# Middle unit's causal mask moved from GpSimd to VectorE, with a second mask table in PSUM and its own semaphore

A Trainium2 kernel in raw Bass, reviewed for correctness before it was run.

## The reference

~~~python
import numpy as np
import jax
import jax.numpy as jnp
def _softmax(x, axis=-1):
    return jax.nn.softmax(x, axis=axis)
def _gelu(x):
    return jax.nn.gelu(x, approximate=True)
def _silu(x):
    return jax.nn.silu(x)
def _sigmoid(x):
    return jax.nn.sigmoid(x)
def _layernorm(x, axis=-1, eps=1e-05):
    m = jnp.mean(x, axis=axis, keepdims=True)
    v = jnp.var(x, axis=axis, keepdims=True)
    return (x - m) / jnp.sqrt(v + eps)
def _scatter_add(tgt, idx, src, axis=0):
    return tgt.at[idx].add(src)
def _segment_sum(src, seg, n):
    return jax.ops.segment_sum(src, seg, n)
kernel_name = 'mk_seq_preln_d1_jaxref_r8_34f60e'
def setup_inputs(seed: int=0):
    np.random.seed(seed)
    _w = jnp.asarray
    def _L0_attn_setup():
        import jax, jax.numpy as jnp
        import numpy as np
        EPS = 1e-05
        NUM_HEADS = 16
        FEATURE_DIM = 16
        CHUNK = 64
        def _phi(x):
            f = x.shape[-1]
            return (x[..., :, None] * x[..., None, :]).reshape(*x.shape[:-1], f * f)
        key = jax.random.key(seed)
        ks = jax.random.split(key, 5)
        b, l, d = (4, 256, 128)
        h, f = (NUM_HEADS, FEATURE_DIM)
        hd = d // h
        scale = 0.02
        return {'hidden_states': jax.random.normal(ks[0], (b, l, d), jnp.float32), 'Wq': jax.random.normal(ks[1], (d, h * f), jnp.float32) * scale, 'Wk': jax.random.normal(ks[2], (d, h * f), jnp.float32) * scale, 'Wv': jax.random.normal(ks[3], (d, h * hd), jnp.float32) * scale, 'Wo': jax.random.normal(ks[4], (h * hd, d), jnp.float32) * scale}
    _L0_attn_in = _L0_attn_setup()
    def _L0_ffn_setup():
        import jax, jax.numpy as jnp
        import numpy as np
        B, S, D, E, K = (4, 256, 128, 8, 2)
        H = 4 * D
        key = jax.random.key(seed)
        ks = jax.random.split(key, 4)
        sc = lambda n: 1.0 / np.sqrt(n)
        return {'x': jax.random.normal(ks[0], (B, S, D), jnp.float32), 'gate_w': jax.random.normal(ks[1], (D, E), jnp.float32) * sc(D), 'gate_b': jnp.zeros((E,), jnp.float32), 'w1': jax.random.normal(ks[2], (E, D, H), jnp.float32) * sc(D), 'b1': jnp.zeros((E, H), jnp.float32), 'w2': jax.random.normal(ks[3], (E, H, D), jnp.float32) * sc(H), 'b2': jnp.zeros((E, D), jnp.float32)}
    _L0_ffn_in = _L0_ffn_setup()
    _d = {'L0_attn_hidden_states': _L0_attn_in['hidden_states'], 'L0_attn_Wq': _L0_attn_in['Wq'], 'L0_attn_Wk': _L0_attn_in['Wk'], 'L0_attn_Wv': _L0_attn_in['Wv'], 'L0_attn_Wo': _L0_attn_in['Wo'], 'L0_ffn_gate_w': _L0_ffn_in['gate_w'], 'L0_ffn_gate_b': _L0_ffn_in['gate_b'], 'L0_ffn_w1': _L0_ffn_in['w1'], 'L0_ffn_b1': _L0_ffn_in['b1'], 'L0_ffn_w2': _L0_ffn_in['w2'], 'L0_ffn_b2': _L0_ffn_in['b2']}
    _x0 = _d['L0_attn_hidden_states']
    _d['L0_attn_hidden_states'] = jax.random.normal(jax.random.fold_in(jax.random.key(seed), 1), (16, 256, 128), dtype=_x0.dtype)
    del _x0
    return _d
def reference(L0_attn_hidden_states, L0_attn_Wq, L0_attn_Wk, L0_attn_Wv, L0_attn_Wo, L0_ffn_gate_w, L0_ffn_gate_b, L0_ffn_w1, L0_ffn_b1, L0_ffn_w2, L0_ffn_b2):
    def _L0_attn_ref(hidden_states, Wq, Wk, Wv, Wo):
        import jax, jax.numpy as jnp
        import numpy as np
        EPS = 1e-05
        NUM_HEADS = 16
        FEATURE_DIM = 16
        CHUNK = 64
        def _phi(x):
            f = x.shape[-1]
            return (x[..., :, None] * x[..., None, :]).reshape(*x.shape[:-1], f * f)
        b, l, d = hidden_states.shape
        h, f = (NUM_HEADS, FEATURE_DIM)
        hd = d // h
        q = (hidden_states @ Wq).reshape(b, l, h, f).transpose(0, 2, 1, 3)
        k = (hidden_states @ Wk).reshape(b, l, h, f).transpose(0, 2, 1, 3)
        v = (hidden_states @ Wv).reshape(b, l, h, hd).transpose(0, 2, 1, 3)
        q = q * f ** (-0.5)
        n = l // CHUNK
        qc = q.reshape(b, h, n, CHUNK, f)
        kc = k.reshape(b, h, n, CHUNK, f)
        vc = v.reshape(b, h, n, CHUNK, hd)
        phi_q = _phi(qc)
        phi_k = _phi(kc)
        mask = jnp.tril(jnp.ones((CHUNK, CHUNK), dtype=q.dtype))
        def step(carry, inp):
            S, z = carry
            pq, pk, qi, ki, vi = inp
            inter_o = jnp.einsum('bhcf,bhfd->bhcd', pq, S)
            inter_z = jnp.einsum('bhcf,bhf->bhc', pq, z)
            A = jnp.einsum('bhcf,bhsf->bhcs', qi, ki) ** 2 * mask
            intra_o = jnp.einsum('bhcs,bhsd->bhcd', A, vi)
            intra_z = A.sum(-1)
            o = (inter_o + intra_o) / (inter_z + intra_z + EPS)[..., None]
            S = S + jnp.einsum('bhcf,bhcd->bhfd', pk, vi)
            z = z + pk.sum(2)
            return ((S, z), o)
        f2 = f * f
        S0 = jnp.zeros((b, h, f2, hd), q.dtype)
        z0 = jnp.zeros((b, h, f2), q.dtype)
        xs = (jnp.moveaxis(phi_q, 2, 0), jnp.moveaxis(phi_k, 2, 0), jnp.moveaxis(qc, 2, 0), jnp.moveaxis(kc, 2, 0), jnp.moveaxis(vc, 2, 0))
        _, o = jax.lax.scan(step, (S0, z0), xs)
        o = jnp.moveaxis(o, 0, 2).reshape(b, h, l, hd)
        o = o.transpose(0, 2, 1, 3).reshape(b, l, h * hd)
        return o @ Wo
    def _L0_ffn_ref(x, gate_w, gate_b, w1, b1, w2, b2):
        import jax, jax.numpy as jnp
        import numpy as np
        B, S, D, E, K = (4, 256, 128, 8, 2)
        H = 4 * D
        Bx, Sx, Dx = x.shape
        n_exp = w1.shape[0]
        logits = jnp.einsum('bsd,de->bse', x, gate_w) + gate_b
        scores = jax.nn.softmax(logits, axis=-1)
        topk_s, topk_i = jax.lax.top_k(scores, K)
        onehot = jax.nn.one_hot(topk_i, n_exp, dtype=scores.dtype)
        dispatch = jnp.einsum('bske,bsk->bse', onehot, topk_s)
        xf = x.reshape(-1, Dx)
        wf = dispatch.reshape(-1, n_exp)
        out = jnp.zeros_like(xf)
        for i in range(n_exp):
            wi = wf[:, i:i + 1]
            h = jax.nn.relu(xf * wi @ w1[i] + b1[i])
            y = h @ w2[i] + b2[i]
            out = jnp.where(wi > 0, y, out)
        return out.reshape(Bx, Sx, Dx)
    x = L0_attn_hidden_states
    x = x + _L0_attn_ref(_layernorm(x, axis=-1), L0_attn_Wq, L0_attn_Wk, L0_attn_Wv, L0_attn_Wo)
    x = x + _L0_ffn_ref(_layernorm(x, axis=-1), L0_ffn_gate_w, L0_ffn_gate_b, L0_ffn_w1, L0_ffn_b1, L0_ffn_w2, L0_ffn_b2)
    return x
_drawn_inputs = setup_inputs
def setup_inputs(seed=0):
    import zlib
    import numpy as np
    out = dict(_drawn_inputs(seed))
    spreads = {'L0_ffn_gate_b': (0.0, 0.1), 'L0_ffn_b1': (0.0, 0.1), 'L0_ffn_b2': (0.0, 0.1)}
    factors = {}
    for name, (base, spread) in spreads.items():
        noise = np.random.default_rng([zlib.crc32(name.encode()), seed]).standard_normal(out[name].shape)
        drawn = base * np.exp(spread * noise) if base else spread * noise
        out[name] = jnp.asarray(drawn.astype(out[name].dtype))
    for name, factor in factors.items():
        out[name] = (out[name] * factor).astype(out[name].dtype)
    return out
~~~

## The kernel before

This version passed the check below.

Parts that the change does not touch are left out, as marked.

~~~python
import math
import numpy as np
import concourse.bass as bass
from concourse import mybir
from contextlib import ExitStack
def after(engine, semaphore, count):
    if not (isinstance(count, int) and count <= 0):
        engine.wait_ge(semaphore, count)
def attention_moe_kernel(nc, x, Wq, Wk, Wv, Wo, gate_w, gate_b, w1, b1, w2, b2, out):
    fp32 = mybir.dt.float32
    bf16 = mybir.dt.bfloat16
    i32 = mybir.dt.int32
    ALU = mybir.AluOpType
    ACT = mybir.ActivationFunctionType
    AX = mybir.AxisListType
    NB, L, D = x.shape
    P = 128
    NTK = L // P
    H, F, HD = 16, 16, 8
    E, _, FF = w1.shape
    FC = FF // P
    TOK = NB * L
    LN_EPS = 1e-5
    ATT_EPS = 1e-5
    TINY = 1e-30
    Q_SCALE = float(F) ** -0.5
    HG = P // F
    NG = H // HG
    STRIP = 32
    SUB = 16
    GH = P // STRIP
    CH = P // 2
    NK = L // CH
    PLACE = [(c - 1) % NK for c in range(NK)]
    MEETS = [(0, L), (0, L - CH), (CH, L - CH), (2 * CH, L - CH)]
    UNITS = [[(0, 0), (0, 3), (0, 2)], [(0, 1), (1, 1)], [(1, 0), (1, 3), (1, 2)]]
    NU = len(UNITS)
    WIDTH = [sum(MEETS[c][1] - MEETS[c][0] for _, c in unit) for unit in UNITS]
    PAIR = 2
    NP = NB // PAIR
    PT = PAIR * NTK
    DE = D + E
    VW = D // 2 + E
    ROWW = D + 3
    MEAN, FACTOR, IDCOL = D, D + 1, D + 2
    SHIFT = MEAN
    REGION = TOK + P
    PADDED = 3
    NOWHERE = TOK
    TILES = TOK // P + E - 1
    EARLY = NP - 2
    WAVE = EARLY * PT - (E - 1)
    LENGTH = (WAVE, TILES - WAVE)
    PACK, BITS = 8, 3
    WORDS = -(-max(LENGTH) // PACK)
    WIDE = WORDS * PACK
    XR, W1, Y, XWT, HT = 20, 6, 10, 4, 3
    LAG = 2
    region = nc.dram_tensor("expert_rows", (E * REGION + P, ROWW), fp32, kind="Internal").ap()
    ctx = ExitStack()
    with ctx:
        def sb(name, shape, dt=fp32):
            return ctx.enter_context(nc.sbuf_tensor(name, shape, dt))
        def sem(name):
            return ctx.enter_context(nc.semaphore(name))
# ... lines 66 to 107 left out
        v_ext = [sb(f"v_ext{i}", [P, NK, H // 2, STRIP]) for i in range(2)]
        scores = [[sb(f"scores{u}{i}", [P, GH, WIDTH[u]]) for i in range(2 if u < 2 else 1)] for u in range(NU)]
        u_sb = sb("u_sb", [P, L // STRIP, NG, 2, SUB])
        o_sb = sb("o_sb", [P, L // STRIP, NG, 2, HD])
# ... lines 112 to 142 left out
        sc = ctx.enter_context(nc.psum_tensor("sc", [P, GH, 512], fp32))
        av, p5, p6, p7 = [ctx.enter_context(nc.psum_tensor(n, [P, 512], fp32)) for n in ("av", "p5", "p6", "p7")]
        values = p5[:, 0:NK * VW].rearrange("p (c d) -> p c d", c=NK)
        projected = [bank[:, 0:NTK * DE].rearrange("p (j d) -> p j d", j=NTK) for bank in (av, p5)]
        def output_bank(b):
            return projected[0 if b < NB - TAIL else 1]
        den, rden = [p7[:, 32 * i:32 * (i + 1)].rearrange("p (n r) -> p n r", r=2) for i in range(2)]
        class Small:
            def __init__(self, bank):
                at = 64
                def place(*shape):
                    nonlocal at
                    n = math.prod(shape)
                    ap, at = bank[:, at:at + n], at + n
                    axes = " ".join(f"a{i}" for i in range(len(shape)))
                    return ap.rearrange(f"p ({axes}) -> p {axes}", **{f"a{i}": v for i, v in enumerate(shape) if i})
                self.raw = place(PAIR, NTK, E)
                self.scaled = place(PT, E)
                self.logit = place(PT, E)
                self.rank = place(PT, E)
                n = PT * E * E
                self.gap = place(PT, E, E)
                at -= n
                self.rsum = bank[:, at:at + PT]
                at += PT
                self.score, self.key, self.place = [
                    bank[:, at + PT * E * i:at + PT * E * (i + 1)].rearrange("p (j e) -> p j e", j=PT) for i in range(3)]
                at += 3 * PT * E
                self.taken = bank[:, at:at + 2 * PT].rearrange("p (n j) -> p n j", n=2)
        smalls = [Small(p7), Small(late_small)]
        def small(k):
            return smalls[0 if k < EARLY else 1]
        def counted(k):
            bank, at = (p6, 0) if k < EARLY else (p7, NTK * DE)
            return bank[:, at:at + (PT + 1) * E]
        first_k = [p5[:, 0:L], av[:, 0:L]]
        first_q = [p6[:, 0:L], av[:, L:2 * L]]
        turned, centred, gated = p7[:, 0:D], p7[:, D:DE], p7[:, DE:DE + E]
        gate_w_at = wv_sb[:, 0, D // 2:VW]
        up_bank = [[sc[:, 0, :], sc[:, 1, :]], [sc[:, 2, :], sc[:, 3, :]]]
        xw_bank = p6[:, :]
        down_bank = [av[:, :], p5[:, :]]
        wk_in = sem("wk_in")
        wq_in = sem("wq_in")
        wo_in = sem("wo_in")
        wv_in = sem("wv_in")
# ... lines 189 to 193 left out
        pool_step = sem("pool_step")
        dve_const = sem("dve_const")
        gate_step = sem("gate_step")
        gate_made = sem("gate_made")
# ... lines 198 to 205 left out
        xnT_ready = sem("xnT_ready")
        q_done = sem("q_done")
        k_done = sem("k_done")
        half_q = sem("half_q")
        half_k = sem("half_k")
        half_q_ready = sem("half_q_ready")
        half_k_ready = [sem(f"half_k_ready{r}") for r in range(2)]
        q_ready = sem("q_ready")
        k_ready = [sem(f"k_ready{r}") for r in range(2)]
        v_done = sem("v_done")
        v_ready = sem("v_ready")
        raw_ready = sem("raw_ready")
        scored = sem("scored")
        squared = sem("squared")
        masked = sem("masked")
        av_done = sem("av_done")
        u_ready = sem("u_ready")
        den_step = sem("den_step")
        oT_ready = sem("oT_ready")
        wo_done = sem("wo_done")
        x2_ready = sem("x2_ready")
        ln2_step = sem("ln2_step")
        ln2_stats = sem("ln2_stats")
        ln2_var = sem("ln2_var")
        ln2_rstd = sem("ln2_rstd")
        logit_step = sem("logit_step")
        shifted_ready = sem("shifted_ready")
        expo_ready = sem("expo_ready")
        route_step = sem("route_step")
        onehot_ready = sem("onehot_ready")
        prefix_done = sem("prefix_done")
# ... lines 237 to 257 left out
        MOE_WEIGHTS = 3 * 16
        CORE, LATE, TAIL, LOGITS, CHOICE, SEND = 1, 2, 3, 4, 5, 6
        PERIODS = range(-1, NB + CORE)
        def of(p, lag):
            return p - lag if 0 <= p - lag < NB else None
        def pair_of(p, lag):
            return (p - lag) // PAIR if 0 <= p - lag < NB and (p - lag) % PAIR == 0 else None
        def ln1_count(b):
            return b + 1 if b < PAIR else b // PAIR + PAIR
        def ln1_stats_count(b):
            return ln1_count(b) if b < 3 * PAIR else b - 1
        def of_pair(t, k):
            return t[:, PAIR * k:PAIR * k + PAIR]
        def flat(ap):
            return ap.rearrange("p b j -> p (b j)")
        def unit(b, u):
            return scores[u][b % len(scores[u])]
        def diagonal(b, u):
            if u == 1:
                return unit(b, u)[:, :, :].rearrange("p c (n t) -> p c n t", n=2)[:, :, :, 0:CH]
            return unit(b, u)[:, :, L - CH:L + 2 * CH].rearrange("p c (n t) -> p c n t", n=3)
        def not_after(own):
            return causal[:, :].unsqueeze(1).unsqueeze(1).broadcast_to(own.shape)
        def by_chunk(ap):
            return ap.rearrange("p (g n t) -> p g n t", n=NK, t=CH)
        def loaded(engine, table, most):
            return nc.values_load_multi_w_load_instructions(
                table, engines=[engine.engine], min_val=0, max_val=most,
                skip_runtime_bounds_check_because="the table's entries are clamped to that range")[1]
        def experts(engine, w):
            engine.wait_ge(table_ready[w], 1)
            words = loaded(engine, expert_i[w][0:1, :], E ** PACK - 1)
            return [(words[t // PACK] >> (BITS * (t % PACK))) & (E - 1) for t in range(LENGTH[w])]
        def written(engine, t):
            if t >= 0:
                engine.wait_ge(y_out[t % Y], 16 * (t // Y + 1))
        block = ctx.enter_context(nc.Block(no_gpsimd_drain=True))
        @block.sync
        def _(sp):
# ... lines 297 to 316 left out
            for i in range(REGION // (PADDED * P)):
                lo = PADDED * P * i
                sp.dma_start(regions[:, lo:lo + PADDED * P, :].rearrange("e (p k) w -> p e (k w)", p=P),
                             pad_rows[:, :, :].rearrange("p k w -> p (k w)").unsqueeze(1)
                             .broadcast_to([P, E, PADDED * ROWW])).then_inc(pads_in[i], 16)
            sp.dma_start(region[E * REGION:E * REGION + P, :], pad_rows[:, 0, :]).then_inc(pads_in[-1], 16)
            def load_w1(t, e):
# ... lines 324 to 341 left out
            LEAD, SOME = 4, 4
            def places(t):
                t -= WAVE
                return loaded(sp, row_i[1][0:1, t:min(t + SOME, TILES - WAVE)], E * REGION)
            row = row + places(WAVE)
            for padded in pads_in:
# ... lines 348 to 361 left out
        def _(act):
            def copy_gate():
                act.wait_ge(gate_step, 1)
                nc.scalar.copy(wv_sb[:, :, D // 2:VW], centred.unsqueeze(1).broadcast_to([P, 2, E])).then_inc(gate_made, 1)
            def square(b, u):
                act.wait_ge(scored, NU * b + u + 1)
                after(act, av_done, b - 1 if u < 2 else b)
                nc.scalar.activation(unit(b, u)[:, :, :], sc[:, :, 0:WIDTH[u]], ACT.Square,
                                     scale=Q_SCALE).then_inc(squared, 1)
            def exponent(k):
                act.wait_ge(shifted_ready, k + 1)
# ... lines 373 to 407 left out
            copy_xnT(0)
            act.wait_ge(dve_const, 2)
            half_keys(0, half_k, half_k_ready[0])
            def first_period():
# ... lines 412 to 415 left out
                square(0, 1)
                act.wait_ge(dve_const, 5)
                place_v(0)
                copy_q(1)
# ... lines 420 to 474 left out
            for t in range(TILES):
# ... lines 476 to 482 left out
                if t == WAVE - 3:
                    e = e + experts(act, 1)
        @block.gpsimd
        def _(pool):
            nc.gpsimd.memset(ident[:, :], 0.0)
            nc.gpsimd.memset(before[:, :], 1.0)
            nc.gpsimd.memset(ones[:, :], 1.0)
            nc.gpsimd.memset(triangle[:, :], 1.0)
            nc.gpsimd.memset(minus_half[:, :, :], -0.5)
            nc.gpsimd.memset(ties[:, :, :], -TINY)
            nc.gpsimd.memset(base[:, :], -float(REGION))
            nc.gpsimd.iota(parity_i[:, :], pattern=[[0, 1]], base=0, channel_multiplier=1).then_inc(pool_step, 1)
            pool.wait_ge(pool_step, 1)
            nc.gpsimd.affine_select(out=ident[:, :], in_=ident[:, :], compare_op=ALU.not_equal, fill=1.0,
                                    base=0, pattern=[[-1, P]], channel_multiplier=1).then_inc(pool_step, 1)
            nc.gpsimd.affine_select(out=before[:, :], in_=before[:, :], compare_op=ALU.is_gt, fill=0.0,
                                    base=0, pattern=[[1, P]], channel_multiplier=-1)
            nc.gpsimd.affine_select(out=triangle[:, :], in_=triangle[:, :], compare_op=ALU.is_ge, fill=0.0,
                                    base=0, pattern=[[1, P]], channel_multiplier=-1)
            nc.gpsimd.affine_select(out=ties[:, :, :], in_=ties[:, :, :], compare_op=ALU.is_gt, fill=TINY,
                                    base=0, pattern=[[1, E], [-1, E]], channel_multiplier=0)
            nc.gpsimd.iota(number1_i[:, :], pattern=[[1, E]], base=1, channel_multiplier=0)
            nc.gpsimd.iota(tile_i[:, :], pattern=[[1, WIDE]], base=0, channel_multiplier=0).then_inc(pool_step, 1)
            pool.wait_ge(pool_step, 3)
            nc.gpsimd.tensor_copy(number1[:, :], number1_i[:, :])
            nc.gpsimd.tensor_copy(tile_no[:, :], tile_i[:, :])
            def mask(b, u):
                pool.wait_ge(squared, NU * b + u + 1)
                if b == 0 and u == 0:
                    pool.wait_ge(dve_const, 3)
                own = diagonal(b, u)
                nc.gpsimd.tensor_tensor(own, own, not_after(own), ALU.mult).then_inc(masked, 1)
            def norm1_root(b, at):
                n = ln1_count(b)
                pool.wait_ge(ln1_stats, ln1_stats_count(at.stop - 1))
                nc.gpsimd.tensor_scalar_add(ve1[:, at, :], mv1[:, at, :, 1], LN_EPS).then_inc(ln1_var, 1)
                pool.wait_ge(ln1_var, n)
                nc.gpsimd.tensor_tensor(rstd1[:, at, :], ve1[:, at, :], minus_half[:, 0:at.stop - at.start, :],
                                        ALU.pow).then_inc(ln1_rstd, 1)
            def norm2_root(k):
                pool.wait_ge(ln2_stats, PAIR * k + PAIR)
                nc.gpsimd.tensor_scalar_add(of_pair(ve2, k), of_pair(rows, k)[:, :, :, FACTOR],
                                            LN_EPS).then_inc(ln2_var, 1)
                pool.wait_ge(ln2_var, k + 1)
                nc.gpsimd.tensor_tensor(of_pair(rstd2, k), of_pair(ve2, k), minus_half[:, :, :],
                                        ALU.pow).then_inc(ln2_rstd, 1)
            def scatter(b):
# ... lines 530 to 534 left out
                for j in range(NTK):
                    nc.gpsimd.indirect_dma_start(
                        out=region, out_offset=bass.IndirectOffsetOnAxis(ap=slot_i[:, b, j:j + 1], axis=0),
                        in_=rows[:, b, j, :], in_offset=None).then_inc(rows_out[b // (PAIR * EARLY)], 16)
            nc.gpsimd.memset(pad_rows[:, :, :], 0.0)
            nc.gpsimd.iota(rows[:, :, 0, IDCOL].bitcast(i32), pattern=[[L, NB]], base=CH, channel_multiplier=1)
            nc.gpsimd.iota(rows[0:CH, :, 1, IDCOL].bitcast(i32), pattern=[[L, NB]], base=L - CH,
                           channel_multiplier=1).then_inc(pool_step, 1)
            pool.wait_ge(pool_step, 4)
            nc.gpsimd.iota(rows[CH:P, :, 1, IDCOL].bitcast(i32), pattern=[[L, NB]], base=0,
                           channel_multiplier=1).then_inc(pool_step, 1)
            pool.wait_ge(pool_step, 5)
            nc.gpsimd.memset(pad_rows[:, :, IDCOL].bitcast(i32), NOWHERE).then_inc(pool_const, 1)
            for b in range(PAIR):
                norm1_root(b, slice(b, b + 1))
            def send_result(t):
                pool.wait_ge(y_ready, t + 1)
                nc.gpsimd.indirect_dma_start(
                    out=out.rearrange("b l d -> (b l) d"),
                    out_offset=bass.IndirectOffsetOnAxis(ap=xr[t % XR][:, IDCOL:IDCOL + 1].bitcast(i32), axis=0),
                    in_=y_sb[t % Y][:, :], in_offset=None,
                    bounds_check=TOK - 1, oob_is_err=False).then_inc(y_out[t % Y], 16)
            for p in PERIODS:
                core, send, logits = of(p, CORE), of(p, SEND), pair_of(p, LOGITS)
                if core is None:
                    continue
                if p == NB:
                    scatter(send)
                if pair_of(p, -2) is not None and p > PAIR:
                    norm1_root(p + 2, slice(p + 2, p + 2 + PAIR))
                mask(core, 0)
                if p == NB:
                    scatter(send + 1)
                if p == 1:
                    norm1_root(PAIR, slice(PAIR, 2 * PAIR))
                if logits is not None:
                    norm2_root(logits)
                mask(core, 1)
                if p == 1:
                    norm1_root(2 * PAIR, slice(2 * PAIR, 3 * PAIR))
                if send is not None and p < NB:
                    scatter(send)
                mask(core, 2)
            norm2_root(NP - 1)
            scatter(NB - 4)
            scatter(NB - 3)
            for t in range(TILES):
                if t == 6:
                    scatter(NB - 2)
                    scatter(NB - 1)
                send_result(t)
        @block.vector
        def _(dve):
# ... lines 588 to 598 left out
            def norm1_apply(b):
                dve.wait_ge(ln1_rstd, ln1_count(b))
                after(dve, tn_done, b - 1)
                for j in range(NTK):
                    ins = nc.vector.tensor_scalar(xn[b % 2][:, j, :], rows[:, b, j, 0:D], mv1[:, b, j, 0:1],
                                                  rstd1[:, b, j:j + 1], ALU.subtract, ALU.mult)
                ins.then_inc(xn_ready, 1)
                nc.vector.tensor_tensor(std1[:, b, :], ve1[:, b, :], rstd1[:, b, :], ALU.mult)
            dve.wait_ge(pool_step, 1)
            nc.vector.tensor_single_scalar(parity_i[:, :], parity_i[:, :], F, op=ALU.bitwise_and).then_inc(dve_const, 1)
            dve.wait_ge(dve_const, 1)
            nc.vector.tensor_scalar(parity[:, 0:1], parity_i[:, :], 0.0, None, ALU.is_equal)
            nc.vector.tensor_scalar(parity[:, 1:2], parity_i[:, :], 0.0, None, ALU.is_gt)
            for k in range(PACK):
                nc.vector.memset(powers[:, k:k + 1], float(E ** k))
            nc.vector.memset(upto_w[:, 0:1], 0.0)
            dve.wait_ge(pool_step, 2)
            nc.vector.tensor_scalar_add(centre[:, :], ident[:, :], -1.0 / D).then_inc(dve_const, 1)
            norm1_stats((0,), 1)
            norm1_apply(0)
            norm1_stats((1,), 2)
            nc.vector.memset(v_ext[0][:, :, :, :], 0.0)
            dve.wait_ge(pool_step, 3)
            for r in range(2):
                half = slice(CH * r, CH * (r + 1))
                nc.vector.tensor_copy(causal[half, :], triangle[half, half])
            nc.vector.memset(onehot[:, :, :], 0.0).then_inc(dve_const, 1)
            def norm1_scales(b):
                dve.wait_ge(ln1_rstd, ln1_count(b))
                at = slice(b, b + PAIR)
                nc.vector.scalar_tensor_tensor(out=shift1[:, at, :], in0=mv1[:, at, :, 0], scalar=-1.0, in1=rstd1[:, at, :],
                                               op0=ALU.mult, op1=ALU.mult).then_inc(x_scaled, 1)
                nc.vector.tensor_tensor(std1[:, at, :], ve1[:, at, :], rstd1[:, at, :], ALU.mult)
            def part_k(b):
                dve.wait_ge(k_ready[0], b + 1)
                after(dve, scored, NU * (b - 1))
                nc.vector.tensor_scalar(k_sb[b % 2][:, :, :, 1, :], by_chunk(p5[:, :]), parity[:, 1:2], None,
                                        ALU.mult).then_inc(k_ready[1], 1)
            def half_keys(h, taken, ready):
                dve.wait_ge(taken, 1)
                nc.vector.tensor_scalar(k_sb[0][:, h:h + 1, :, 1, :], by_chunk(first_k[h]), parity[:, 1:2], None,
                                        ALU.mult).then_inc(ready, 1)
            def half_queries(h, done, ready):
                dve.wait_ge(done, 1)
                nc.vector.tensor_copy(q_sb[0][:, h * L:(h + 1) * L], first_q[h]).then_inc(ready, 1)
            def gate_x(b):
                dve.wait_ge(v_ready, b + 1)
                for r in range(2):
                    half = slice(CH * r, CH * (r + 1))
                    ins = nc.vector.tensor_tensor(raw_x[half, b, :, :], values[half, r::2, D // 2:VW],
                                                  std1[half, b, :].unsqueeze(2).broadcast_to([CH, NTK, E]), ALU.mult)
                ins.then_inc(raw_ready, 1)
            def spread(b):
                dve.wait_ge(av_done, b + 1)
                nc.vector.transpose(u_sb[:, :, :, :, :].rearrange("p n g r w -> p g n (r w)"),
                                    av[:, :].rearrange("p (g n w) -> p g n w", g=NG, w=STRIP)).then_inc(u_ready, 1)
            def divide(b):
                dve.wait_ge(u_ready, b + 1)
                heads = u_sb[:, :, :, :, :].rearrange("p n g r w -> p (n g) r w")
                nc.vector.tensor_scalar_add(den, heads[:, :, :, HD], ATT_EPS).then_inc(den_step, 1)
                dve.wait_ge(den_step, 3 * b + 1)
                nc.vector.reciprocal(rden, den).then_inc(den_step, 1)
                dve.wait_ge(den_step, 3 * b + 2)
                nc.vector.tensor_tensor(o_sb[:, :, :, :, :].rearrange("p n g r d -> p (n g) r d"), heads[:, :, :, 0:HD],
                                        rden.unsqueeze(3).broadcast_to([P, NG * L // STRIP, 2, HD]),
                                        ALU.mult).then_inc(den_step, 1)
                dve.wait_ge(den_step, 3 * b + 3)
                after(dve, wo_done, b)
# ... lines 667 to 682 left out
            def wide(ap):
                return ap.unsqueeze(2).broadcast_to([P, PT, E])
            def shared(ap):
                return ap.unsqueeze(1).broadcast_to([P, PT, E])
            def logits_then(k, n, ins):
                ins.then_inc(logit_step, 1)
                dve.wait_ge(logit_step, 7 * k + n)
            def route_logits(k):
# ... lines 691 to 694 left out
                then(1, nc.vector.tensor_tensor(t.scaled, t.raw.rearrange("p b j e -> p (b j) e"),
                                                wide(flat(of_pair(rstd2, k))), ALU.mult))
                then(2, nc.vector.tensor_tensor(t.logit, t.scaled, shared(gb_sb[:, :]), ALU.add))
                nc.vector.tensor_copy(logit_s[:, :, :], t.logit)
# ... lines 699 to 702 left out
            def route_ahead(k):
                def then(n, ins):
                    logits_then(k, n, ins)
                t = small(k)
                then(4, nc.vector.tensor_tensor(t.gap, t.logit.unsqueeze(2).broadcast_to([P, PT, E, E]),
                                                logit_s[:, :, :].unsqueeze(3).broadcast_to([P, PT, E, E]), ALU.subtract))
                then(5, nc.vector.tensor_tensor(ahead[:, :, :, :], t.gap,
                                                ties[:, :, :].unsqueeze(1).broadcast_to([P, PT, E, E]), ALU.is_ge))
            def route_best(k):
                def then(n, ins):
                    logits_then(k, n, ins)
                then(6, nc.vector.reduce_sum(small(k).rank, ahead[:, :, :, :], AX.X))
                then(7, nc.vector.scalar_tensor_tensor(out=best[:, :, :], in0=small(k).rank, scalar=1.5,
                                                       in1=shared(number1[:, :]), op0=ALU.is_lt, op1=ALU.mult))
            def choice_then(k, n, ins):
                ins.then_inc(route_step, 1)
# ... lines 719 to 754 left out
            def route_rows(k):
# ... lines 756 to 763 left out
                nc.vector.scalar_tensor_tensor(out=flat(of_pair(slot_i, k)), in0=chosen[:, :], scalar=float(REGION),
                                               in1=small(k).taken[:, 1, :], op0=ALU.mult, op1=ALU.add).then_inc(slots_ready, 1)
            ts = [0]
            def tabled(ins):
# ... lines 768 to 798 left out
            def tiles_before(parts):
                ntile, step, cum = parts[0:3]
                tabled(nc.vector.tensor_tensor(below[:, :, :], upto[:, :, :],
                                               ntile.unsqueeze(1).broadcast_to([1, E, E]), ALU.mult))
                tabled(nc.vector.reduce_sum(cum, below[:, :, :], AX.X))
            def tiles_passed(parts):
                step, cum, tile_e, skipped = parts[1], parts[2], parts[4], parts[5]
                tabled(nc.vector.tensor_tensor(passed[:, :, :], tile_no[:, :].unsqueeze(2).broadcast_to([1, WIDE, E]),
                                               over_tiles(cum), ALU.is_ge))
                nc.vector.reduce_sum(tile_e, passed[:, :, :], AX.X)
                tabled(nc.vector.tensor_tensor(skipped, passed[:, :, :], over_tiles(step), ALU.mult))
            def tiles_packed(parts):
                tile_e, skipped, skip, weighted = parts[4:8]
                nc.vector.reduce_sum(skip, skipped, AX.X)
                tabled(nc.vector.scalar_tensor_tensor(
                    out=weighted, in0=tile_e.rearrange("p (n k) -> p n k", n=WORDS), scalar=float(E - 1),
                    in1=powers[:, :].unsqueeze(1).broadcast_to([1, WORDS, PACK]), op0=ALU.min, op1=ALU.mult))
            def table_done(parts, w, at):
                skip, weighted, packed, t_row = parts[6:10]
# ... lines 818 to 821 left out
            def first_left(parts):
# ... lines 823 to 827 left out
                nc.vector.memset(had[:, E:E + 1], 0.0)
                nc.vector.tensor_scalar(first_b, had[:, 0:1], float(P), None, ALU.mult)
                tabled(nc.vector.tensor_scalar(less[:, :], had[:, 0:E], -1.0, rest, ALU.mult, ALU.add))
                tabled(nc.vector.tensor_tensor(more, had[:, 1:E + 1], less[:, :], ALU.add))
                nc.vector.tensor_scalar(step_b[:, :], more, float(P), REGION - P * rest, ALU.mult, ALU.add)
                nc.vector.tensor_tensor(tile_row_b[:, :], tile_row[:, :], first_b.broadcast_to([1, WIDE]),
                                        ALU.add).then_inc(left_ready, 1)
            first, second = table_parts(p6), table_parts(p7)
            for p in PERIODS:
                new, core, late, tail, nxt = of(p, 0), of(p, CORE), of(p, LATE), of(p, TAIL), of(p, -1)
                logits, choice = pair_of(p, LOGITS), pair_of(p, CHOICE)
                if p == 0:
# ... lines 840 to 843 left out
                    nc.vector.tensor_copy(woT[:, :], turned).then_inc(gate_made, 1)
                    nc.vector.memset(v_ext[1][:, :, :, :], 0.0).then_inc(dve_const, 1)
                    dve.wait_ge(gate_step, 3)
                    nc.vector.tensor_copy(wo_sb[:, D:DE], gated).then_inc(gate_made, 1)
                    half_queries(1, q_done, q_ready)
                    dve.wait_ge(dve_const, 4)
                    for i in range(2):
                        for r in range(2):
                            last = nc.vector.memset(v_ext[i][CH * r:CH * (r + 1), :, :, SUB * r + HD:SUB * r + HD + 1], 1.0)
                    last.then_inc(dve_const, 1)
                    half_keys(1, k_ready[0], k_ready[1])
                    dve.wait_ge(pool_step, 3)
                    nc.vector.tensor_scalar(upto[:, :, :], ties[0:1, :, :].rearrange("p a b -> p b a"), 0.0, None, ALU.is_gt)
                    nc.vector.tensor_scalar(tile_row[:, :], tile_i[:, :], float(P), None, ALU.mult)
                    norm1_stats((2, 3), ln1_count(2))
                    gate_x(0)
                if p == 1:
                    norm1_apply(2)
                    part_k(1)
                    norm1_apply(3)
                    norm1_stats((4, 5), ln1_count(4))
                    continue
                if core is None or core < 1:
                    continue
                gate_x(core)
                if tail is not None:
                    residual(tail)
                    norm2_stats(tail)
                if p == NB:
                    first_counts(first)
                    tiles_before(first)
                    tiles_passed(first)
                    tiles_packed(first)
                    table_done(first, 0, tile_row)
                if new is not None:
                    part_k(new)
                if pair_of(p, -2) is not None:
                    norm1_scales(p + 2)
                if p + 4 < NB:
                    norm1_stats((p + 4,), ln1_stats_count(p + 4))
                if choice is not None:
                    route_sum(choice)
                    route_score(choice)
                    route_onehot(choice)
                    route_place(choice)
                if late is not None:
                    spread(late)
                    divide(late)
                if p == NB:
                    first_left(first)
                if choice is not None:
                    route_taken(choice)
                    route_rows(choice)
                if logits is not None:
                    if logits == 0:
                        dve.wait_ge(bias_in, 16)
                    route_logits(logits)
                    route_ahead(logits)
                    route_best(logits)
            def relu_high(t, e):
                dve.wait_ge(up_done, t + 1)
# ... lines 905 to 971 left out
        def _(pe):
            def mm(o, l, r, start=True, stop=True):
                return nc.tensor.matmul(o, lhsT=l, rhs=r, start=start, stop=stop)
            def transpose(o, i):
                return nc.tensor.transpose(o, i, ident[:, :])
            def pieces(u):
                at = 0
# ... lines 979 to 982 left out
            def score(b, u):
# ... lines 984 to 987 left out
                if u == (1 if b == 0 else 0):
                    pe.wait_ge(q_ready, b + 1)
                    pe.wait_ge(k_ready[0], b + 1)
                    pe.wait_ge(k_ready[1], b + 1)
                after(pe, squared, NU * b + u)
                for g, c, lo, hi, at in pieces(u):
                    for n in range(GH):
                        strip = slice(STRIP * n, STRIP * (n + 1))
                        last = mm(sc[:, n, at], k_sb[b % 2][strip, g, PLACE[c], :, :].rearrange("p r t -> p (r t)"),
                                  q_sb[b % 2][strip, g * L + lo:g * L + hi])
                last.then_inc(scored, 1)
            def weigh(b):
                pe.wait_ge(v_ready, b + 1)
                after(pe, u_ready, b)
                after(pe, x2_ready, min(b, NB - TAIL))
                def weigh_piece(u, g, c, lo, hi, at):
                    for n in range(GH):
                        ins = mm(av[STRIP * n:STRIP * (n + 1), g * L + lo:g * L + hi],
                                 v_ext[b % 2][:, PLACE[c], GH * g + n, :], unit(b, u)[:, n, at], start=c == 0, stop=c == 1)
                    return ins
                both = list(pieces(1))
                pe.wait_ge(masked, NU * b + 1)
                for piece in pieces(0):
                    weigh_piece(0, *piece)
                pe.wait_ge(masked, NU * b + 2)
                weigh_piece(1, *both[0])
                pe.wait_ge(masked, NU * b + 3)
                for piece in pieces(2):
                    weigh_piece(2, *piece)
                weigh_piece(1, *both[1]).then_inc(av_done, 1)
            def transpose_xn(b):
                pe.wait_ge(xn_ready, b + 1)
                if b == 1:
                    pe.wait_ge(half_q_ready, 1)
                else:
                    after(pe, q_ready, b)
                for j in range(NTK):
                    last = transpose(p6[:, j * P:(j + 1) * P], xn[b % 2][:, j, :])
                last.then_inc(tn_done, 1)
            def project_q(b):
                pe.wait_ge(xnT_ready, b + 1)
                after(pe, counts_read, (b - 1 - CHOICE) // PAIR + 1)
# ... lines 1030 to 1040 left out
            def project_v(b):
# ... lines 1042 to 1048 left out
                for c in range(NK):
                    for r in range(2):
                        last = mm(values[CH * r:CH * (r + 1), c, :], xnT[b % 2][:, c * CH:(c + 1) * CH], wv_sb[:, r, :])
                last.then_inc(v_done, 1)
            def project_o(b):
# ... lines 1054 to 1087 left out
            stay_busy(6, sc[:, 0, :])
            pe.wait_ge(dve_const, 2)
            centre_gate()
            stay_busy(2, sc[:, 0, :])
# ... lines 1092 to 1143 left out
            def go_up(t):
                pe.wait_ge(w1_in[t % W1], 16 * (t // W1 + 1))
                pe.wait_ge(xwT_ready, t + 1)
                if t == 0:
                    pe.wait_ge(squared, NU * NB)
                after(pe, hT_low, t - 1)
                after(pe, hT_high, t - 1)
# ... lines 1151 to 1195 left out
_INS = ['L0_attn_hidden_states', 'L0_attn_Wq', 'L0_attn_Wk', 'L0_attn_Wv', 'L0_attn_Wo', 'L0_ffn_gate_w',
        'L0_ffn_gate_b', 'L0_ffn_w1', 'L0_ffn_b1', 'L0_ffn_w2', 'L0_ffn_b2']
def kernel(**inputs):
# ... lines 1199 to 1205 left out
    D, H, HD, GH = 128, 16, 8, 4
# ... lines 1207 to 1209 left out
    for name in _INS:
        a = _np.ascontiguousarray(laid[name])
        arrays[f"in_{name}"] = a
        args.append(nc.dram_tensor(f"in_{name}", a.shape, _mybir.dt.from_np(a.dtype), kind="ExternalInput").ap())
    shape = inputs[_INS[0]].shape
    args.append(nc.dram_tensor("out_0", shape, _mybir.dt.float32, kind="ExternalOutput").ap())
# ... lines 1216 to 1219 left out
~~~

## The change

The change takes one of the three causal-mask multiplies per batch row off GpSimd and gives it to VectorE, so that the two engines share the masking. VectorE reads a second copy of the mask from spare columns of the PSUM bank `p7`, so its multiply has only one SBUF input and does not compete with GpSimd's reads. A new semaphore `middle_masked` tells TensorE when the middle unit is ready, and `masked` now counts two steps per batch row.

~~~diff
--- before.py
+++ after.py
@@ -169,8 +169,9 @@
                     bank[:, at + PT * E * i:at + PT * E * (i + 1)].rearrange("p (j e) -> p j e", j=PT) for i in range(3)]
                 at += 3 * PT * E
                 self.taken = bank[:, at:at + 2 * PT].rearrange("p (n j) -> p n j", n=2)
         smalls = [Small(p7), Small(late_small)]
+        causal_too = p7[:, 448:448 + CH]
         def small(k):
             return smalls[0 if k < EARLY else 1]
         def counted(k):
             bank, at = (p6, 0) if k < EARLY else (p7, NTK * DE)
@@ -217,8 +218,9 @@
         raw_ready = sem("raw_ready")
         scored = sem("scored")
         squared = sem("squared")
         masked = sem("masked")
+        middle_masked = sem("middle_masked")
         av_done = sem("av_done")
         u_ready = sem("u_ready")
         den_step = sem("den_step")
         oT_ready = sem("oT_ready")
@@ -275,10 +277,10 @@
         def diagonal(b, u):
             if u == 1:
                 return unit(b, u)[:, :, :].rearrange("p c (n t) -> p c n t", n=2)[:, :, :, 0:CH]
             return unit(b, u)[:, :, L - CH:L + 2 * CH].rearrange("p c (n t) -> p c n t", n=3)
-        def not_after(own):
-            return causal[:, :].unsqueeze(1).unsqueeze(1).broadcast_to(own.shape)
+        def not_after(own, table):
+            return table.unsqueeze(1).unsqueeze(1).broadcast_to(own.shape)
         def by_chunk(ap):
             return ap.rearrange("p (g n t) -> p g n t", n=NK, t=CH)
         def loaded(engine, table, most):
             return nc.values_load_multi_w_load_instructions(
@@ -510,9 +512,9 @@
                 pool.wait_ge(squared, NU * b + u + 1)
                 if b == 0 and u == 0:
                     pool.wait_ge(dve_const, 3)
                 own = diagonal(b, u)
-                nc.gpsimd.tensor_tensor(own, own, not_after(own), ALU.mult).then_inc(masked, 1)
+                nc.gpsimd.tensor_tensor(own, own, not_after(own, causal[:, :]), ALU.mult).then_inc(masked, 1)
             def norm1_root(b, at):
                 n = ln1_count(b)
                 pool.wait_ge(ln1_stats, ln1_stats_count(at.stop - 1))
                 nc.gpsimd.tensor_scalar_add(ve1[:, at, :], mv1[:, at, :, 1], LN_EPS).then_inc(ln1_var, 1)
@@ -568,9 +570,8 @@
                 if p == 1:
                     norm1_root(PAIR, slice(PAIR, 2 * PAIR))
                 if logits is not None:
                     norm2_root(logits)
-                mask(core, 1)
                 if p == 1:
                     norm1_root(2 * PAIR, slice(2 * PAIR, 3 * PAIR))
                 if send is not None and p < NB:
                     scatter(send)
@@ -621,8 +622,9 @@
             dve.wait_ge(pool_step, 3)
             for r in range(2):
                 half = slice(CH * r, CH * (r + 1))
                 nc.vector.tensor_copy(causal[half, :], triangle[half, half])
+                nc.vector.tensor_copy(causal_too[half, :], triangle[half, half])
             nc.vector.memset(onehot[:, :, :], 0.0).then_inc(dve_const, 1)
             def norm1_scales(b):
                 dve.wait_ge(ln1_rstd, ln1_count(b))
                 at = slice(b, b + PAIR)
@@ -647,8 +649,14 @@
                     half = slice(CH * r, CH * (r + 1))
                     ins = nc.vector.tensor_tensor(raw_x[half, b, :, :], values[half, r::2, D // 2:VW],
                                                   std1[half, b, :].unsqueeze(2).broadcast_to([CH, NTK, E]), ALU.mult)
                 ins.then_inc(raw_ready, 1)
+            def mask_middle(b):
+                dve.wait_ge(squared, NU * b + 2)
+                if b == 0:
+                    dve.wait_ge(dve_const, 4)
+                own = diagonal(b, 1)
+                nc.vector.tensor_tensor(own, own, not_after(own, causal_too), ALU.mult).then_inc(middle_masked, 1)
             def spread(b):
                 dve.wait_ge(av_done, b + 1)
                 nc.vector.transpose(u_sb[:, :, :, :, :].rearrange("p n g r w -> p g n (r w)"),
                                     av[:, :].rearrange("p (g n w) -> p g n w", g=NG, w=STRIP)).then_inc(u_ready, 1)
@@ -861,8 +869,9 @@
                     norm1_apply(2)
                     part_k(1)
                     norm1_apply(3)
                     norm1_stats((4, 5), ln1_count(4))
+                    mask_middle(0)
                     continue
                 if core is None or core < 1:
                     continue
                 gate_x(core)
@@ -885,8 +894,9 @@
                     route_sum(choice)
                     route_score(choice)
                     route_onehot(choice)
                     route_place(choice)
+                mask_middle(core)
                 if late is not None:
                     spread(late)
                     divide(late)
                 if p == NB:
@@ -1005,14 +1015,14 @@
                         ins = mm(av[STRIP * n:STRIP * (n + 1), g * L + lo:g * L + hi],
                                  v_ext[b % 2][:, PLACE[c], GH * g + n, :], unit(b, u)[:, n, at], start=c == 0, stop=c == 1)
                     return ins
                 both = list(pieces(1))
-                pe.wait_ge(masked, NU * b + 1)
+                pe.wait_ge(masked, 2 * b + 1)
                 for piece in pieces(0):
                     weigh_piece(0, *piece)
-                pe.wait_ge(masked, NU * b + 2)
+                pe.wait_ge(middle_masked, b + 1)
                 weigh_piece(1, *both[0])
-                pe.wait_ge(masked, NU * b + 3)
+                pe.wait_ge(masked, 2 * b + 2)
                 for piece in pieces(2):
                     weigh_piece(2, *piece)
                 weigh_piece(1, *both[1]).then_inc(av_done, 1)
             def transpose_xn(b):
~~~

## The check

The check is the build for the chip, then a run in the instruction-level simulator with its race detector on. The run must end, and the outputs must be finite and agree with the reference within bounds. The ways it can end:

A. it passes
B. a data race: two accesses to the same memory (SBUF, PSUM or DRAM) that nothing orders, a PSUM bank conflict among them
C. a semaphore race: a wait that different increments can meet, or an increment or clear that is not ordered with a wait and can change what the wait sees
D. deadlock or hang: instructions wait on each other for ever, whether the build finds the cycle, the simulator stops, or the run times out
E. NaN or inf turns up in an output or on the way
F. wrong values: finite, but they differ from the reference by more than the check allows
G. a read of memory that was never written or still holds another tile's data, or an access out of bounds
H. the build refuses the kernel: no space, an operand or instruction that the hardware rules do not allow, or a check of the builder such as low-precision accumulation
I. the chip stops the program with an error

## The review, before the run

**Columns of `p7`.** With PAIR=2, NTK=2, E=8 and PT=4, `Small(p7)` starts at 64. Its `raw`, `scaled`, `logit` and `rank` take 32 columns each, up to 192, and `gap` takes 256, up to 448. `den` and `rden` hold 0:64, `turned`/`centred`/`gated` hold 0:144, and the late `counted` holds 272:312. `p7[:, 448:512]` is therefore free in bytes. A later matmul with `start=True` clears written bits in the bank, not the data, so the table survives `gated`.

**Counts.** GpSimd now increments `masked` twice per row, and `weigh` waits for `2 * b + 1` and `2 * b + 2`. `middle_masked` has one producer, one increment per row and the wait `b + 1`. The calls cover row 0 at p == 1 and rows 1 to 15 at p = 2 to 16. Safe in the visible code.

**Scores buffer.** VectorE waits for `squared` at `NU * b + 2`, so ACT's write of unit 1 has landed. ACT reuses the double buffer only after `av_done` reaches `b - 1`, and that weighing waited for `middle_masked`. Safe.

**Shapes and numerics.** `own` is [128, 4, 2, 64] and the table broadcasts over the two middle dims as before. Everything is fp32 and the 0/1 values are the same. The instruction has only one PSUM input.

**Same-engine read.** `dve.wait_ge(dve_const, 4)` covers the table copies, which precede the third increment.

**Deadlock.** VectorE now waits on the current row's second square before `spread(late)`. That needs TensorE to reach `score(core, 1)` and ACT to reach `square(core, 1)` without first waiting for VectorE's later work in that period. Of VectorE's work, `weigh(late)` needs only the previous period's mask and `spread`, and the residual already issued. `onehot` is produced before the new call. The hidden TensorE and ACT loops leave some risk from `exponent`, `project_o` or `project_q`.

**Bank `p7` in steady state.** During rows 0 to 15 only VectorE is seen using it. The late `counted` matmuls come after `route_onehot` for pair 6, which follows the last mask in VectorE's order. Safe.

**Bank `p7` in the prologue.** This place deserves the least trust. VectorE now writes `causal_too[half, :]` between its second and third `dve_const` increments. TensorE runs `pe.wait_ge(dve_const, 2)` and then `centre_gate()`, which fills `centred` at `p7[:, 128:136]`. ACT's `copy_gate` waits only for `gate_step` 1 and then reads `centred`.

From its second `dve_const` increment to the table copies, VectorE waits on input loads, GpSimd's `ln1_rstd` and `pool_step` 3. None of those comes from TensorE or ACT. VectorE's first access to `p7` used to be the copy of `turned` in period 0, ordered through `gate_step`. The new write comes earlier and has no such wait.

In the other direction, TensorE waits for count 2, not count 3. So the VectorE write is unordered with TensorE's write of `centred` and with ACT's read of it. The `turned` transposes may be exposed too. The columns differ, but the bank and all four quadrants are the same. The Trainium skill's PSUM page says any two of these engines meeting in one bank and quadrant collide, even on disjoint columns.

The old code respects this rule with care. `part_k` waits for `k_ready[0]`, ACT's completion, although both engines only read `p5`. `gate_x` likewise waits for `v_ready`. A detector that orders accesses by bank should report the new write. One that looks only at bytes or at actual overlap in time might not, since `centre_gate` may finish earlier.

A repair would be to write `causal_too` after the wait for `gate_step` 3, when `centred`, `turned` and `gated` are all done and `gate_made` shows that ACT has read.

Chances: A 29%, B 58%, C 1%, D 7%, E 1%, F 1%, G 1%, H 2%, I 0%.

Forecast: B

## The result

The version failed with a data race.

~~~text
PsumBankConflict: PSUM bank conflict (core 0): DVE WRITE(p7) and the earlier PE WRITE(p7) both use PSUM bank 7, partitions 0-31, and nothing orders them: the earlier instruction is PE instruction #7 and engine DVE is only synchronized with PE instructions through #0. Two engines may not access one 2048-byte PSUM bank within the same 32-partition quadrant at the same time, reads included and whether or not their bytes overlap (here partitions 0-127 on PE and 0-63 on DVE): the bank is one single-ported RAM per partition and the hardware does not arbitrate. On trn2 the NEFF runs to completion and NRT reports TRAINIUM_NC_ERROR_TYPE_PSUM_COLLISION (NRT_EXEC_COMPLETED_WITH_ERR, code 1004), a colliding read can return corrupted data and a colliding Activation or DVE write is mostly dropped; measured for every pairing of a PE write, an Activation read or write and a DVE read or write in one block, clean across quadrants and across banks. Order the two with a semaphore wait, or put them on different banks. (neuron-cc's scheduler fences such pairs, in a pass concourse does not run; Tile serializes the accesses to each PSUM bank.)
Prior Instruction I-5018 :  PE Matmult wait:S[gate_in]>=16 out=[dt.float32@p7_set+128:[[512, 128], [1, 8]]] in=[dt.float32@gw_sb_set:[[8, 128], [1, 8]], dt.float32@centre_set:[[128, 128], [1, 128]]] start_tensor_calc=True stop_tensor_calc=True tile_size=(128, 128) tile_position=(0, 0)  update:S[gate_step]++1
Current Instruction I-2710 : DVE TensorCopy out=[dt.float32@p7_set+448:[[512, 64], [1, 64]]] in=[dt.float32@triangle_set:[[128, 64], [1, 64]]] 
~~~

## The repair

A later version passed the same check. Against the failing version:

~~~diff
--- before.py
+++ after.py
@@ -617,19 +617,18 @@
             nc.vector.tensor_scalar_add(centre[:, :], ident[:, :], -1.0 / D).then_inc(dve_const, 1)
             norm1_stats((0,), 1)
             norm1_apply(0)
             norm1_stats((1,), 2)
             nc.vector.memset(v_ext[0][:, :, :, :], 0.0)
             dve.wait_ge(pool_step, 3)
             for r in range(2):
                 half = slice(CH * r, CH * (r + 1))
                 nc.vector.tensor_copy(causal[half, :], triangle[half, half])
-                nc.vector.tensor_copy(causal_too[half, :], triangle[half, half])
             nc.vector.memset(onehot[:, :, :], 0.0).then_inc(dve_const, 1)
             def norm1_scales(b):
                 dve.wait_ge(ln1_rstd, ln1_count(b))
                 at = slice(b, b + PAIR)
                 nc.vector.scalar_tensor_tensor(out=shift1[:, at, :], in0=mv1[:, at, :, 0], scalar=-1.0, in1=rstd1[:, at, :],
                                                op0=ALU.mult, op1=ALU.mult).then_inc(x_scaled, 1)
                 nc.vector.tensor_tensor(std1[:, at, :], ve1[:, at, :], rstd1[:, at, :], ALU.mult)
             def part_k(b):
                 dve.wait_ge(k_ready[0], b + 1)
@@ -646,20 +645,18 @@
             def gate_x(b):
                 dve.wait_ge(v_ready, b + 1)
                 for r in range(2):
                     half = slice(CH * r, CH * (r + 1))
                     ins = nc.vector.tensor_tensor(raw_x[half, b, :, :], values[half, r::2, D // 2:VW],
                                                   std1[half, b, :].unsqueeze(2).broadcast_to([CH, NTK, E]), ALU.mult)
                 ins.then_inc(raw_ready, 1)
             def mask_middle(b):
                 dve.wait_ge(squared, NU * b + 2)
-                if b == 0:
-                    dve.wait_ge(dve_const, 4)
                 own = diagonal(b, 1)
                 nc.vector.tensor_tensor(own, own, not_after(own, causal_too), ALU.mult).then_inc(middle_masked, 1)
             def spread(b):
                 dve.wait_ge(av_done, b + 1)
                 nc.vector.transpose(u_sb[:, :, :, :, :].rearrange("p n g r w -> p g n (r w)"),
                                     av[:, :].rearrange("p (g n w) -> p g n w", g=NG, w=STRIP)).then_inc(u_ready, 1)
             def divide(b):
                 dve.wait_ge(u_ready, b + 1)
                 heads = u_sb[:, :, :, :, :].rearrange("p n g r w -> p (n g) r w")
@@ -848,18 +845,21 @@
                     half_queries(0, half_q, half_q_ready)
                     half_keys(0, half_k_ready[0], half_k_ready[1])
                     norm1_apply(1)
                     dve.wait_ge(gate_step, 2)
                     nc.vector.tensor_copy(woT[:, :], turned).then_inc(gate_made, 1)
                     nc.vector.memset(v_ext[1][:, :, :, :], 0.0).then_inc(dve_const, 1)
                     dve.wait_ge(gate_step, 3)
                     nc.vector.tensor_copy(wo_sb[:, D:DE], gated).then_inc(gate_made, 1)
                     half_queries(1, q_done, q_ready)
+                    for r in range(2):
+                        half = slice(CH * r, CH * (r + 1))
+                        nc.vector.tensor_copy(causal_too[half, :], triangle[half, half])
                     dve.wait_ge(dve_const, 4)
                     for i in range(2):
                         for r in range(2):
                             last = nc.vector.memset(v_ext[i][CH * r:CH * (r + 1), :, :, SUB * r + HD:SUB * r + HD + 1], 1.0)
                     last.then_inc(dve_const, 1)
                     half_keys(1, k_ready[0], k_ready[1])
                     dve.wait_ge(pool_step, 3)
                     nc.vector.tensor_scalar(upto[:, :, :], ties[0:1, :, :].rearrange("p a b -> p b a"), 0.0, None, ALU.is_gt)
                     nc.vector.tensor_scalar(tile_row[:, :], tile_i[:, :], float(P), None, ALU.mult)
~~~

## Which parts matter

Each of these was run through the same check:

- only the part of the repair at lines 626 to 626 (from `nc.vector.tensor_copy(causal_too[half, :], triangle[half, half])`) of the failing version: read memory that it had not written, or went out of bounds ("RuntimeError: Attempt to read data for psum tensor p7 (id: 5) accessed memory that's uninitialized")
- only the part of the repair at lines 655 to 656 (from `if b == 0:`) of the failing version: failed with a data race, as before
- only the part of the repair at lines 857 to 857 (from `dve.wait_ge(dve_const, 4)`) of the failing version: failed with a data race, as before
- the repair without its part at lines 626 to 626 (from `nc.vector.tensor_copy(causal_too[half, :], triangle[half, half])`) of the failing version: failed with a data race, as before
- the repair without its part at lines 655 to 656 (from `if b == 0:`) of the failing version: passed the check
- the repair without its part at lines 857 to 857 (from `dve.wait_ge(dve_const, 4)`) of the failing version: read memory that it had not written, or went out of bounds ("RuntimeError: Attempt to read data for psum tensor p7 (id: 5) accessed memory that's uninitialized")

## Why

**The fault.** The change puts the second mask table at `causal_too = p7[:, 448:448 + CH]` and fills it in VectorE's prologue with `nc.vector.tensor_copy(causal_too[half, :], triangle[half, half])`. The columns are free, but the bank is not: TensorE writes `centred`, which is `p7[:, D:DE]`, columns 128 to 135, in the same part of the run.

**The order of events.**
1. VectorE computes `centre` and raises `dve_const` to 2.
2. TensorE passes `pe.wait_ge(dve_const, 2)` and runs `centre_gate()`. The tool's prior instruction is a matmul from `gw_sb` and `centre` into `p7_set+128`, 8 columns, which updates `gate_step`.
3. VectorE goes on through its norm work, the memset of `v_ext[0]` and `dve.wait_ge(pool_step, 3)`, then writes `p7_set+448`, 64 columns on partitions 0-63. That is the copy for `r` = 0.

TensorE waits for VectorE at count 2, but nothing makes VectorE wait for TensorE before step 3. The one visible wait of that kind, `after(dve, tn_done, b - 1)` in `norm1_apply(0)`, has a count of -1, so `after` skips it. The tool agrees: "engine DVE is only synchronized with PE instructions through #0", while the matmul is #7. The bank is shared, so the tool objects although columns 128 to 135 and 448 to 511 do not overlap.

**What removes it.** Two parts of the repair are needed, and the runs of parts decide this.
- Removing the early copy. The repair without this part fails with the race as before.
- Adding the copies in period 0, after `dve.wait_ge(gate_step, 3)` and `half_queries(1, q_done, q_ready)`. The repair without this part, and the removal alone, both fail with an uninitialised read of `p7`, because no line fills the table.

This is a cure. VectorE now waits for the third `gate_step` increment, so the `centred` matmul that raised `gate_step` is finished before VectorE writes the bank.

**What has nothing to do with it.** Dropping `if b == 0:` and `dve.wait_ge(dve_const, 4)` from `mask_middle` is tidying: the repair that keeps them passes. After the move, count 4 would not cover the copies anyway, since the memset of `v_ext[1]` that raises it stands before them.

By the code, another chain covers the copies. They precede `half_keys(1, k_ready[0], k_ready[1])` in VectorE's order. `score(0, 1)` waits for `k_ready[1]`, `square(0, 1)` waits for `scored`, and `mask_middle(0)` waits for `squared` at 2. The repaired version passes with that.

**Not settled.** The tool names only the first conflict. Whether ScalarE's read of `centred`, the write of `turned`, or the second copy on partitions 64-127 would also have been reported is not run. What orders ScalarE's read before the moved copies is not traced here; that the repaired version passes suggests it is ordered.

## On a chip

By the Trainium skill's PSUM page it can do harm: if the two writes meet in one bank and quadrant, the run ends with status 1004 and the VectorE write is mostly dropped, which would leave the mask table wrong. Whether the two would meet in time on a chip is not shown by any run above.

## The review in hindsight

The review named the fault and its letter. The deciding step was to stop at "free in bytes" only for the columns, and then to walk the prologue of `p7` in both directions: "TensorE waits for count 2, not count 3", and "The new write comes earlier and has no such wait." The tool's pair is the one it named, the VectorE write against TensorE's write of `centred`. Its suggested place for the copies, after the wait for `gate_step` 3, is where the repair put them.

It kept 29% for a pass because a detector might go by bytes or by actual overlap. The message says the bank counts "whether or not their bytes overlap".

The deadlock chance rested on the hidden TensorE and ScalarE loops. The repaired version keeps both calls of `mask_middle` where they were and passes, so that placement does not hang in the check.

## What to carry to other kernels

When a change puts a new table into spare columns of a PSUM bank, list every engine that touches that bank around the new write and around each read of the table, not only those that touch the columns. For each one, find the wait that orders it with that write or read. A wait of engine X on engine Y does not keep Y's later work behind X's, so look for the edge that points the other way. A write moved to a later place must also be ordered before every reader, and an older semaphore count may no longer cover it.
